# A change to a kernel

A Trainium2 kernel in Tile for eight cores. Each change is traced through the code before it is run; then its result is given, and at the end why.

## The inputs

From the reference program:

~~~python
kernel_name = 'mk_decoder_postln_d1_seqx_r8_a3f4e9'
~~~

The reference program's inputs, by name, type and shape, before any split over the cores:

~~~text
x: bfloat16 [4, 256, 256]
ctx_2048: bfloat16 [4, 256, 256]
L0_attn_Wq1: bfloat16 [256, 128]
L0_attn_Wq2: bfloat16 [128, 512]
L0_attn_Wk1: bfloat16 [256, 128]
L0_attn_Wk2: bfloat16 [128, 512]
L0_attn_Wv: bfloat16 [256, 512]
L0_attn_Wo: bfloat16 [512, 256]
L0_attn_norm_w: bfloat16 [512]
L0_ffn_w_gate: bfloat16 [1024, 256]
L0_ffn_w_up: bfloat16 [1024, 256]
L0_ffn_w_down: bfloat16 [256, 1024]
~~~

## The kernel

This version passes the check below.

~~~python
from contextlib import ExitStack
from concourse import bass, mybir
from concourse.libnrt import (
    TRN2_NUM_CORES_PER_NODE as NODE,
    PhysicalAddress,
    get_dma_mask_from_physical,
    logical_to_physical_core_id,
)
BF = mybir.dt.bfloat16
F32 = mybir.dt.float32
I32 = mybir.dt.int32
ACT = mybir.ActivationFunctionType
ALU = mybir.AluOpType
AX = mybir.AxisListType
ET = mybir.EngineType
DEN_LO, DEN_HI = 2.0**-60, 2.0**60
def input_shard_spec():
    return {
        "x": (("core_a", "core_b"), None, None),
        "ctx_2048": (("core_a", "core_b"), "hbm", None),
        "L0_attn_Wo": (("core_a", "core_b"), None),
        "L0_attn_norm_w": (("core_a", "core_b"),),
        "L0_ffn_w_gate": (("core_a", "core_b", "hbm"), None),
        "L0_ffn_w_up": (("core_a", "core_b", "hbm"), None),
        "L0_ffn_w_down": (None, ("core_a", "core_b", "hbm")),
    }
def gather_plan(node_id_4):
    phys = [logical_to_physical_core_id(lg, node_id_4, trn_type="TRN2") for lg in range(NODE)]
    sends = {}
    for lg, src in enumerate(phys):
        dst = phys[lg - lg % 8]
        sends[src] = (lg % 8, dst, get_dma_mask_from_physical(src, dst))
    return sends
def gather_to_rank0(tc, mine, every, out):
    nc = tc.nc
    rows = out.rearrange("b n d -> (b n) d").rearrange("(r p) d -> p r d", p=128)
    nc.sync.dma_start(out=rows[:, 0, :], in_=mine[:])
    plans = [gather_plan(0), gather_plan(1)]
    sets = ((1, 4), (4, 8))
    totals = []
    for lo, hi in sets:
        n = {
            sum(bin(m).count("1") for r, d, m in plan.values() if d == dst and lo <= r < hi)
            for plan in plans
            for _, dst, _ in plan.values()
        }
        assert len(n) == 1, n
        totals.append(n.pop())
    with tc.collective(replica_groups=[list(range(8))], shared_outs=[e[:] for e in every], sems=2) as cc:
        for arm in tc.SwitchCoreId([ET.Pool], n=NODE if plans[0] == plans[1] else 4 * NODE):
            rank, dst, mask = plans[arm.node_id_4 & 1][arm.pa.phys]
            if rank:
                to = PhysicalAddress.from_phys(dst)
                k = rank >= 4
                cc.remote_dma(
                    every[k][:, rank - sets[k][0], :], mine[:], remote_sem=cc.sems[k],
                    pid=to.pnc, routing_id=to.rid, dma_engine_mask=mask,
                )
            else:
                cc.wait_entry_barrier(synchronizes=[e[:] for e in every])
                for k in range(2):
                    cc.wait_inc(cc.sems[k], totals[k], acquire=[every[k][:]])
    for k, (lo, hi) in enumerate(sets):
        nc.sync.dma_start(out=rows[:, lo:hi, :], in_=every[k][:])
def kernel(tc, ins, outs):
    nc = tc.nc
    stack = ExitStack()
    x, ctx = ins["x"], ins["ctx_2048"]
    out = outs[0]
    with (
        tc.sbuf_pool(name="w", bufs=1) as wp,
        tc.sbuf_pool(name="act", bufs=1) as ap,
        tc.psum_pool(name="pm", bufs=6) as pm,
        tc.psum_pool(name="pw", bufs=1) as pwp,
        tc.manual_schedule(engines={ET.PE, ET.Activation, ET.DVE, ET.Pool}),
    ):
        xs = wp.tile([128, 2, 256], BF, name="xs")
        nc.scalar.preload_act_table_set("sigmoid_and_others")
        def psT(name):
            return pm.tile([128, 1024], BF, name=name, tag="m")
        def psH(name):
            return pm.tile([128, 512], F32, name=name, tag="m")[:, 0:256]
        def psB(name):
            return pm.tile([128, 512], F32, name=name, tag="m")
        cx = wp.tile([128, 256], BF, name="cx")
        wk1 = wp.tile([128, 2, 128], BF, name="wk1")
        wk2 = wp.tile([128, 512], BF, name="wk2")
        wq1 = wp.tile([128, 2, 128], BF, name="wq1")
        wq2 = wp.tile([128, 512], BF, name="wq2")
        wv = wp.tile([128, 2, 512], BF, name="wv")
        wo = wp.tile([128, 256], BF, name="wo")
        nw = wp.tile([128, 1], BF, name="nw")
        wg = wp.tile([128, 256], BF, name="wg")
        wu = wp.tile([128, 256], BF, name="wu")
        wd = wp.tile([128, 2, 128], BF, name="wd")
        ld = nc.sync.dma_start
        nc.gpsimd.dma_start(out=wk1[:], in_=ins["L0_attn_Wk1"].rearrange("(p c) h -> p c h", c=2))
        with nc.allow_non_contiguous_dma(reason="tiny"):
            nc.gpsimd.dma_start(out=nw[:], in_=ins["L0_attn_norm_w"].rearrange("(p t) -> p t", t=1))
        for t in range(2):
            ld(out=xs[:, t, :], in_=x[0][128 * t : 128 * t + 128, :])
        for c in range(2):
            ld(out=wv[:, c, :], in_=ins["L0_attn_Wv"].rearrange("(p c) h -> p c h", c=2)[:, c, :])
            if c == 0:
                ld(out=wk2[:], in_=ins["L0_attn_Wk2"][:, :])
        ld(out=wo[:], in_=ins["L0_attn_Wo"][:, :])
        ld(out=wq1[:], in_=ins["L0_attn_Wq1"].rearrange("(p c) h -> p c h", c=2))
        ld(out=wq2[:], in_=ins["L0_attn_Wq2"][:, :])
        ld(out=wg[:], in_=ins["L0_ffn_w_gate"][:, :])
        ld(out=wu[:], in_=ins["L0_ffn_w_up"][:, :])
        with nc.allow_non_contiguous_dma(reason="column shard"):
            ld(out=wd[:], in_=ins["L0_ffn_w_down"].rearrange("(c p) h -> p c h", p=128))
        for p in (slice(0, 64), slice(64, 128)):
            ld(out=cx[p, :], in_=ctx[0][p, :])
        wz = wp.tile([128, 256], BF, name="wz")
        nc.vector.memset(wz[:], 0.0)
        halfP = nc.tensor.partition_id() % 2
        halfV = nc.vector.partition_id() % 2
        ident = wp.tile([128, 128], BF, name="ident")
        nc.gpsimd.memset(ident[:], 1.0)
        nc.gpsimd.affine_select(
            out=ident[:], in_=ident[:], pattern=[[-1, 128]], compare_op=ALU.is_equal,
            fill=0.0, base=0, channel_multiplier=1,
        )
        halfG = nc.gpsimd.partition_id() % 2
        CM = wp.tile([128, 2, 256], BF, name="CM")
        nc.gpsimd.memset(CM[:], -1.0 / 256)
        for c in range(2):
            nc.gpsimd.tensor_tensor(CM[:, c, c * 128 : c * 128 + 128], CM[:, c, c * 128 : c * 128 + 128], ident[:], op=ALU.add)
        wrm = pwp.tile([128, 1024], F32, name="wrm", tag="w")
        def warm(n, to=wrm[:, 0:256]):
            for _ in range(n):
                nc.tensor.matmul(to, wz[:, 0:128], wz[:], start=True, stop=True)
        warm(4)
        xT = ap.tile([128, 2, 257], BF, name="xT")
        nc.vector.memset(xT[:, :, 0:1], 0.0)
        ones1 = wp.tile([128, 1], BF, name="ones1")
        nc.vector.memset(ones1[:], 1.0)
        onesv = wp.tile([128, 128], BF, name="onesv")
        nc.vector.memset(onesv[:], 1.0 / 256)
        mxp = wp.tile([128, 2, 4, 32], BF, name="mxp")
        nc.vector.memset(mxp[:], 0.0)
        cTo = wp.tile([128, 2, 4, 33], BF, name="cTo")
        nc.vector.memset(cTo[:, :, :, 32:33], 1.0)
        every = [wp.tile([128, 3, 256], BF, name="every0"), wp.tile([128, 4, 256], BF, name="every1")]
        wT = ap.tile([128, 4, 128], BF, name="wT")
        WT = ap.tile([128, 8, 4, 128], BF, name="WT")
        dT = ap.tile([128, 256], BF, name="dT")
        DT = ap.tile([128, 8, 256], BF, name="DT")
        wosO = ap.tile([128, 128], BF, name="wosO")
        wos = ap.tile([128, 4, 256], BF, name="wos")
        agw = stack.enter_context(tc.collective(replica_groups=[list(range(8))], shared_outs=[wos[:], WT[:], DT[:]], sems=8))
        nwf = ap.tile([128, 1], F32, name="nwf")
        nc.gpsimd.tensor_copy(nwf[:], nw[:])
        xsv = xs[:].rearrange("p t (d c) -> p t c d", c=2)
        for t in range(2):
            for c, copy in enumerate((nc.scalar.copy, nc.vector.tensor_copy)):
                ptx = psT("ptx")[:, 0:128]
                nc.tensor.transpose(ptx, xsv[:, t, c, :], ident[:])
                copy(xT[:, c, 1 + 128 * t : 129 + 128 * t], ptx)
        own = bass.ds(halfP * 128 + 1, 128)
        uk = ap.tile([128, 256], BF, name="uk")
        puk = [psH("puk")[:, 0:128] for _ in range(2)]
        for t in range(2):
            for c in range(2):
                nc.tensor.matmul(puk[t], wk1[:, c, :], xT[:, c, 1 + 128 * t : 129 + 128 * t], start=c == 0, stop=c == 1)
        for t in range(2):
            nc.scalar.copy(uk[:, 128 * t : 128 * t + 128], puk[t])
        xd = ap.tile([128, 2, 256], BF, name="xd")
        for c in range(2):
            nc.vector.tensor_sub(xd[:, c, :], xT[:, c, 0:256], xT[:, c, 1:257])
        xg = xs[:, bass.ds(halfG, 1), :].rearrange("p a b -> p (a b)")
        xo = xs[:, bass.ds(halfV, 1), :].rearrange("p a b -> p (a b)")
        stx = ap.tile([128, 6], F32, name="stx")
        mvx = ap.tile([128, 2], F32, name="mvx")
        xc = ap.tile([128, 256], F32, name="xc")
        vxa = ap.tile([128, 1], F32, name="vxa")
        vxb = ap.tile([128, 1], F32, name="vxb")
        stw = ap.tile([128, 6], F32, name="stw")
        mvw = ap.tile([128, 2], F32, name="mvw")
        nc.vector.bn_stats(stx[:], xo)
        nc.vector.bn_aggr(mvx[:], stx[:])
        nc.vector.bn_stats(stw[:], wo[:])
        nc.vector.bn_aggr(mvw[:], stw[:])
        nc.gpsimd.tensor_scalar(wosO[:], wo[:, bass.ds(halfG * 128, 128)], mvw[:, 0:1], nwf[:], op0=ALU.subtract, op1=ALU.mult)
        inc = agw.remote_dma_broadcast_einops(
            wos[:].rearrange("p t (c d) -> p (t c) d", c=2), wosO[:], remote_sem=agw.sems[0], repeat="R p f -> S p R f"
        )
        agw.wait_inc(agw.sems[0], inc, acquire=[wos[:]])
        nc.gpsimd.tensor_scalar(xc[:], xg, mvx[:, 0:1], None, op0=ALU.subtract)
        nc.gpsimd.tensor_scalar(vxa[:], mvx[:, 1:2], 1e-5, 1.0 / 512, op0=ALU.add, op1=ALU.mult)
        nc.gpsimd.tensor_scalar(vxb[:], mvx[:, 1:2], 1e-5, 1e-6, op0=ALU.add, op1=ALU.mult)
        aa = ap.tile([128, 4, 256], F32, name="aa")
        hh = ap.tile([128, 4, 256], BF, name="hh")
        praw, pdv = {}, {}
        def raw(j):
            praw[j] = psH("pr")
            nc.tensor.matmul(praw[j], wk2[:, j * 128 : j * 128 + 128], uk[:], start=True, stop=True)
        def gate1(j):
            nc.scalar.activation(praw[j], praw[j], ACT.Sigmoid)
        def gate2(j):
            nc.scalar.activation(aa[:, j, :], praw[j], ACT.Sigmoid)
        def dv(j, cs=range(2)):
            if 0 in cs:
                pdv[j] = psH("pdv")
            for c in cs:
                nc.tensor.matmul(pdv[j], wv[:, c, j * 128 : j * 128 + 128], xd[:, c, :], start=c == 0, stop=c == 1)
        def scan(j):
            nc.vector.tensor_tensor_scan(hh[:, j, :], pdv[j], aa[:, j, :], 0.0, op0=ALU.add, op1=ALU.mult)
        p0 = [psH("pr")[:, 0:128] for _ in range(2)]
        dv(0, (0,))
        for t in range(2):
            nc.tensor.matmul(p0[t], wk2[:, 0:128], uk[:, 128 * t : 128 * t + 128], start=True, stop=True)
        dv(0, (1,))
        raw(1)
        for p in p0:
            nc.scalar.activation(p, p, ACT.Sigmoid)
        for t, p in enumerate(p0):
            nc.scalar.activation(aa[:, 0, 128 * t : 128 * t + 128], p, ACT.Sigmoid)
        raw(2)
        gate1(1)
        gate1(2)
        gate2(1)
        puq = wrm[:, 512:768]
        for c in range(2):
            nc.tensor.matmul(puq[:, 0:128], wq1[:, c, :], xT[:, c, own], start=c == 0, stop=c == 1)
        uq = ap.tile([128, 128], BF, name="uq")
        raw(3)
        gate2(2)
        gate1(3)
        gate2(3)
        dv(1)
        scan(0)
        nc.vector.tensor_copy(uq[:], puq[:, 0:128])
        dv(2)
        pq = psB("pq")
        for j in range(4):
            nc.tensor.matmul(pq[:, j * 128 : j * 128 + 128], wq2[:, j * 128 : j * 128 + 128], uq[:], start=True, stop=True)
        pv = [psH("pv"), psH("pv")]
        def vh(j):
            o = pv[j // 2][:, j % 2 * 128 : j % 2 * 128 + 128]
            for c in range(2):
                nc.tensor.matmul(o, wv[:, c, j * 128 : j * 128 + 128], xT[:, c, own], start=c == 0, stop=False)
            nc.tensor.matmul(o, ident[:], hh[:, j, bass.ds(halfP * 128, 128)], start=False, stop=True)
        scan(1)
        dv(3)
        vh(0)
        vh(1)
        scan(2)
        sgq = ap.tile([128, 4, 128], BF, name="sgq")
        pqs = ap.tile([128, 2, 128], BF, name="pqs")
        hv = ap.tile([128, 2, 128], BF, name="hv")
        q2 = ap.tile([128, 4, 128], BF, name="q2")
        flat = "p a b -> p (a b)"
        nc.scalar.activation(sgq[:, 0:2].rearrange(flat), pq[:, 0:256], ACT.Sigmoid)
        nc.scalar.copy(pqs[:].rearrange(flat), pq[:, 0:256])
        nc.scalar.activation(sgq[:, 2:4].rearrange(flat), pq[:, 256:512], ACT.Sigmoid)
        nc.scalar.copy(hv[:].rearrange(flat), pv[0])
        nc.scalar.preload_act_table_set("natural_log_exp_and_others")
        nc.gpsimd.tensor_tensor(q2[:, 0:2], sgq[:, 0:2], pqs[:], op=ALU.mult)
        pwg = [psT("pwg")[:, 0:256] for _ in range(2)]
        for k, src in enumerate((wg, wu)):
            for c in range(2):
                nc.tensor.transpose(pwg[k][:, c * 128 : c * 128 + 128], src[:, c * 128 : c * 128 + 128], ident[:])
        scan(3)
        vh(2)
        vh(3)
        nc.vector.tensor_mul(q2[:, 2:4].rearrange(flat), sgq[:, 2:4].rearrange(flat), pq[:, 256:512])
        warm(4)
        oT = ap.tile([128, 4, 128], BF, name="oT")
        sq = ap.tile([128, 4, 128], BF, name="sq")
        py, ps = psH("py"), psH("ps")
        nc.vector.tensor_mul(oT[:, 0:2, :], q2[:, 0:2, :], hv[:])
        for j in (2, 3):
            nc.vector.tensor_mul(oT[:, j, :], q2[:, j, :], pv[1][:, (j - 2) * 128 : (j - 1) * 128])
        nc.vector.tensor_mul(sq[:, 2:4, :], oT[:, 2:4, :], oT[:, 2:4, :])
        nc.gpsimd.tensor_tensor(sq[:, 0:2, :], oT[:, 0:2, :], oT[:, 0:2, :], op=ALU.mult)
        for k in range(2):
            nc.vector.tensor_copy(wT[:, 2 * k : 2 * k + 2, :].rearrange("p a b -> p (a b)"), pwg[k])
        inc = agw.remote_dma_broadcast_einops(
            WT[:].rearrange("p r a b -> p r (a b)"), wT[:].rearrange("p a b -> p (a b)"), remote_sem=agw.sems[1], repeat="R p f -> S p R f"
        )
        agw.wait_inc(agw.sems[1], inc, acquire=[WT[:]])
        for j in range(4):
            nc.tensor.matmul(py, oT[:, j, :], wos[:, j, :], start=j == 0, stop=j == 3)
        for js in ((2, 3), (0, 1)):
            for j in js:
                nc.tensor.matmul(ps[:, 0:1], sq[:, j, :], ones1[:], start=j == 2, stop=j == 1)
        ptc = psT("ptc")
        for c in range(2):
            nc.tensor.transpose(ptc[:, c * 128 : c * 128 + 128], cx[:, c * 128 : c * 128 + 128], ident[:])
        pwd = psH("pwd")
        for c in range(2):
            nc.tensor.matmul(pwd, wd[:, c, :], CM[:, c, :], start=c == 0, stop=c == 1)
        xy = ap.tile([128, 256], BF, name="xy")
        yy = ap.tile([128, 256], BF, name="yy")
        vy = ap.tile([128, 1], F32, name="vy")
        sxy = ap.tile([128, 1], F32, name="sxy")
        e3 = ap.tile([128, 1], F32, name="e3")
        ql = ap.tile([128, 1], F32, name="ql")
        q = ap.tile([128, 1], F32, name="q")
        e2 = ap.tile([128, 1], F32, name="e2")
        seen = ap.tile([1, 1], F32, name="seen")
        r1l = ap.tile([128, 1], F32, name="r1l")
        r1 = ap.tile([128, 1], F32, name="r1")
        warm(9)
        nc.scalar.activation(yy[:], py, ACT.Square, scale=1.0 / 16, accum_out=vy[:])
        nc.scalar.activation(ql[:], ps[:, 0:1], ACT.Ln, bias=1e-6, scale=1.0 / 512)
        nc.scalar.activation(e2[:], ps[:, 0:1], ACT.Identity, bias=vxb[:], scale=vxa[:])
        nc.scalar.activation(q[:], ql[:], ACT.Exp, scale=0.5)
        nc.scalar.copy(seen[:, 0:1], q[0:1, :])
        nc.vector.scalar_tensor_tensor(xy[:], py, 1.0 / 128, xc[:], op0=ALU.mult, op1=ALU.mult, accum_out=sxy[:])
        nc.vector.tensor_add(e3[:], vy[:], e2[:])
        nc.scalar.activation(r1l[:], sxy[:], ACT.Ln, bias=e3[:], scale=q[:])
        nc.scalar.activation(r1[:], r1l[:], ACT.Exp, scale=-0.5)
        nc.scalar.copy(cTo[:, :, :, 0:32], ptc[:, 0:256].rearrange("p (n h c) -> p n h c", n=2, h=4))
        x1p = ap.tile([128, 256], BF, name="x1p")
        nc.vector.scalar_tensor_tensor(x1p[:], xc[:], q[:], py, op0=ALU.mult, op1=ALU.add)
        x1 = ap.tile([128, 256], BF, name="x1")
        for m in range(2):
            nc.vector.tensor_scalar_mul(x1[:, 128 * m : 128 * m + 128], x1p[:, 128 * m : 128 * m + 128], r1[:])
        nc.vector.tensor_copy(dT[:], pwd)
        inc = agw.remote_dma_broadcast_einops(DT[:], dT[:], remote_sem=agw.sems[2], repeat="R p f -> S p R f")
        agw.wait_inc(agw.sems[2], inc, acquire=[DT[:]])
        stack.close()
        for e in every:
            nc.gpsimd.memset(e[:], 0.0)
        sel = wp.tile([128, 128], BF, name="sel")
        nc.gpsimd.memset(sel[:], 0.0)
        for h in range(4):
            nc.gpsimd.memset(sel[32 * h : 32 * h + 1, :], 1.0)
        mine = ap.tile([128, 256], BF, name="mine")
        zs = ap.tile([128, 256], BF, name="zs")
        r3 = ap.tile([128, 1], F32, name="r3")
        x1T = ap.tile([128, 2, 128], BF, name="x1T")
        sc = 1.0 / float(32 ** 0.5)
        def second(pre, nmT, fill):
            main = nmT is None
            fill = fill or (lambda i: None)
            if not main:
                nc.scalar.preload_act_table_set("natural_log_exp_and_others")
            E0 = [ap.tile([128, 256], BF, name=pre + "E0%d" % m) for m in range(2)]
            E12 = ap.tile([128, 1024], BF, name=pre + "E12")
            E3 = ap.tile([128, 512], BF, name=pre + "E3")
            def scores(p, h, m):
                r = slice(32 * h, 32 * h + 32)
                w = m.stop - m.start
                for n in range(2):
                    nc.tensor.matmul(p[:, n * w : n * w + w], cx[r, n * 128 : n * 128 + 128], x1[r, m], start=True, stop=main)
                    if not main:
                        nc.tensor.matmul(p[:, n * w : n * w + w], sel[r, :], nmT[r, m], start=False, stop=True)
            def block(h, n, mc):
                if h == 0:
                    return E0[mc][:, n * 128 : n * 128 + 128]
                lo = n * 256 + mc * 128 + (512 if h == 2 else 0)
                return (E3 if h == 3 else E12)[:, lo : lo + 128]
            for m in range(2):
                pkt = psH(pre + "pkt")
                scores(pkt, 0, slice(128 * m, 128 * m + 128))
                nc.scalar.activation(E0[m][:], pkt, ACT.Exp, scale=sc)
            for h in (1, 2):
                scores(wrm[:, 512 * h - 512 : 512 * h], h, slice(0, 256))
            nc.scalar.activation(E12[:], wrm[:], ACT.Exp, scale=sc)
            pkt = psB(pre + "pkt")
            scores(pkt[:], 3, slice(0, 256))
            nc.scalar.activation(E3[:], pkt[:], ACT.Exp, scale=sc)
            nc.scalar.preload_act_table_set("abs_reciprocal_sqrt_and_small")
            fill(0)
            aT = ap.tile([128, 2, 128], BF, name=pre + "aT")
            aTv = aT[:].rearrange("p k (h c) -> p k h c", h=4)
            rd = ap.tile([128, 4, 2], F32, name=pre + "rd")
            xcT = ap.tile([128, 2, 128], BF, name=pre + "xcT")
            sqT = ap.tile([128, 2, 128], BF, name=pre + "sqT")
            r2 = ap.tile([128, 128], BF, name=pre + "r2")
            x2T = ap.tile([128, 2, 128], BF, name=pre + "x2T")
            b3 = ap.tile([128, 1], F32, name=pre + "b3")
            half = [slice(0, 64), slice(64, 128)]
            def heads(*hs):
                po = {}
                for h in hs:
                    po[h] = psB(pre + "po")[:, 0:66].rearrange("p (k c) -> p k c", k=2)
                    for mc in range(2):
                        for n in range(2):
                            nc.tensor.matmul(po[h][:, mc, :], block(h, n, mc), cTo[:, n, h, :], start=n == 0, stop=n == 1)
                for h in hs:
                    nc.vector.reciprocal(rd[:, h], po[h][:, :, 32])
                for h in hs:
                    nc.vector.tensor_tensor(
                        aTv[:, :, h, :], po[h][:, :, 0:32],
                        rd[:, h].rearrange("p (k o) -> p k o", o=1).to_broadcast([128, 2, 32]), op=ALU.mult)
            def centre(p, a, b):
                off = a // 64 * 64
                for c in range(2):
                    for src in (x1T, aT):
                        for k in range(2):
                            nc.tensor.matmul(p[:, c, a - off : b - off], CM[:, k, c * 128 : c * 128 + 128], src[:, k, a:b], start=src is x1T and k == 0, stop=src is aT and k == 1)
            pa, pb = [psH(pre + "px2")[:, 0:128].rearrange("p (c r) -> p c r", c=2) for _ in range(2)]
            def sums(t):
                pS = psH(pre + "pS")[:, 0:64]
                for c in range(2):
                    nc.tensor.matmul(pS, onesv[:], sqT[:, c, half[t]], start=c == 0, stop=c == 1)
                return pS
            def rstd2(t, pS):
                nc.scalar.activation(r2[:, half[t]], pS, ACT.Abs_reciprocal_sqrt, bias=1e-5)
            def scale2(t):
                nc.vector.tensor_mul(x2T[:, :, half[t]], xcT[:, :, half[t]], r2[:, half[t]].rearrange("p (o r) -> p o r", o=1).to_broadcast([128, 2, 64]))
            heads(0)
            fill(1)
            heads(1, 2)
            heads(3)
            centre(pa, 0, 64)
            centre(pb, 64, 96)
            nc.vector.tensor_copy(xcT[:, :, half[0]], pa)
            centre(pb, 96, 128)
            nc.scalar.activation(sqT[:, :, half[1]], pb, ACT.Square)
            nc.scalar.copy(xcT[:, :, half[1]], pb)
            pu = [psB(pre + "pu"), psB(pre + "pu")]
            def up(t, js):
                for j in js:
                    lo = j % 4 * 128 + half[t].start
                    for c in range(2):
                        nc.tensor.matmul(pu[j // 4][:, lo : lo + 64], WT[:, j, 2 + c, :], xcT[:, c, half[t]], start=c == 0, stop=c == 1)
            up(0, range(0, 4))
            if main:
                cl = ap.tile([128, 8], F32, name="cl")
                ok = ap.tile([128, 8], BF, name="ok")
                rdf = rd[:].rearrange("p a b -> p (a b)")
                nc.vector.tensor_scalar(cl[:], rdf, 1.0 / DEN_HI, 1.0 / DEN_LO, op0=ALU.max, op1=ALU.min)
            nc.vector.tensor_mul(sqT[:, :, half[0]], xcT[:, :, half[0]], xcT[:, :, half[0]])
            if main:
                nc.vector.tensor_tensor(ok[:], cl[:], rdf, op=ALU.is_equal)
            pSa = sums(0)
            rstd2(0, pSa)
            up(0, (4,))
            pSb = sums(1)
            rstd2(1, pSb)
            nc.scalar.preload_act_table_set("silu_and_others")
            scale2(0)
            gd = ap.tile([128, 8, 128], BF, name=pre + "gd")
            us = ap.tile([128, 8, 128], BF, name=pre + "us")
            up(1, range(0, 4))
            up(0, range(5, 8))
            up(1, range(4, 8))
            pS2 = wrm[:, 512:768]
            for c in range(2):
                nc.tensor.matmul(pS2[:, 0:1], sqT[:, c, :], onesv[:, 0:1], start=c == 0, stop=c == 1)
            if main:
                nc.tensor.matmul(pS2[0:1, 8:16], ones1[:], ok[:], start=True, stop=True)
                flf = ap.tile([1, 1], F32, name="flf")
                flag = ap.tile([1, 1], I32, name="flag")
            scale2(1)
            for k in range(2):
                nc.vector.tensor_copy(us[:, 4 * k : 4 * k + 4, :].rearrange("p a b -> p (a b)"), pu[k][:])
                if k == 0:
                    if main:
                        nc.vector.tensor_reduce(flf[:], pS2[0:1, 8:16], axis=AX.X, op=ALU.add)
                    nc.vector.tensor_scalar(b3[:], pS2[:, 0:1], 1e-5, 1e-10, op0=ALU.mult, op1=ALU.add)
            if main:
                nc.vector.tensor_copy(flag[:], flf[:])
            groups = ((0, 1), (2, 3), (4, 5), (6,), (7,))
            for js in groups:
                pg = psB(pre + "pg")[:, 0 : 128 * len(js)]
                for i, j in enumerate(js):
                    for c in range(2):
                        nc.tensor.matmul(pg[:, i * 128 : i * 128 + 128], WT[:, j, c, :], x2T[:, c, :], start=c == 0, stop=c == 1)
                sg = ap.tile([128, 128 * len(js)], BF, name=pre + "sg%d" % js[0])
                nc.scalar.activation(sg[:], pg, ACT.Silu)
                k = slice(js[0], js[-1] + 1)
                nc.vector.tensor_mul(gd[:, k, :].rearrange("p a b -> p (a b)"), sg[:], us[:, k, :].rearrange("p a b -> p (a b)"))
            pz = [psH(pre + "pz")[:, 0:128], wrm[:, 0:128]]
            for t in range(2):
                for c in range(2):
                    nc.tensor.matmul(pz[t], xcT[:, c, :], CM[:, c, t * 128 : t * 128 + 128], start=c == 0, stop=False)
            order = [(t, j) for js in groups[:2] for t in range(2) for j in js]
            order += [(0, 4), (0, 5), (0, 6), (1, 4), (0, 7), (1, 5), (1, 6), (1, 7)]
            for t, j in order:
                nc.tensor.matmul(pz[t], gd[:, j, :], DT[:, j, t * 128 : t * 128 + 128], start=False, stop=j == 7)
            if main:
                good = nc.values_load(flag[0:1, 0:1], min_val=0, max_val=1024, skip_runtime_bounds_check_because="a count of 1024 flags")
            nc.scalar.preload_act_table_set("abs_reciprocal_sqrt_and_small")
            st3 = ap.tile([128, 2, 6], F32, name=pre + "st3")
            mv3 = ap.tile([128, 2], F32, name=pre + "mv3")
            for t in range(2):
                nc.vector.bn_stats(st3[:, t, :], pz[t])
            nc.vector.bn_aggr(mv3[:], st3[:].rearrange("p a b -> p (a b)"))
            nc.scalar.copy(zs[:, 0:128], pz[0])
            nc.vector.tensor_copy(zs[:, 128:256], pz[1])
            nc.scalar.activation(r3[:], mv3[:, 1:2], ACT.Abs_reciprocal_sqrt, bias=b3[:])
            return good if main else None
        wf = []
        def fill(i):
            if i == 0:
                ptx1 = psT("ptx1")
                for c in range(2):
                    nc.tensor.transpose(ptx1[:, c * 128 : c * 128 + 128], x1[:, c * 128 : c * 128 + 128], ident[:])
                nc.vector.tensor_copy(x1T[:].rearrange("p a b -> p (a b)"), ptx1[:, 0:256])
                wf.append(psH("wf"))
                warm(3, wf[0])
            else:
                warm(4, wf[0])
        good = second("s", None, fill)
        for sent in (wosO, wT[:, 0], dT):
            nc.gpsimd.memset(sent[:, 0:1], 0.0)
        with tc.If(good < 1024):
            for h in range(4):
                r = slice(32 * h, 32 * h + 32)
                pqk = psB("pqk")
                for mc in range(2):
                    nc.tensor.matmul(pqk[:, mc * 256 : mc * 256 + 256], x1[r, mc * 128 : mc * 128 + 128], cx[r, :], start=True, stop=True)
                nc.vector.tensor_reduce(mxp[:, :, h, 0], pqk[:].rearrange("p (a b) -> p a b", a=2), axis=AX.X, op=ALU.max, negate=True)
            ptm = psT("ptm")
            for mc in range(2):
                nc.tensor.transpose(ptm[:, mc * 128 : mc * 128 + 128], mxp[:, mc].rearrange("p a b -> p (a b)"), ident[:])
            nmT = ap.tile([128, 256], BF, name="nmT")
            nc.vector.tensor_copy(nmT[:], ptm[:, 0:256])
            second("m", nmT, None)
        nc.vector.tensor_scalar_mul(mine[:], zs[:], r3[:])
        gather_to_rank0(tc, mine, every, out)
~~~

## The check

Each version is built for the chip and then run in the instruction-level simulator with its race detector on. The run must end, and the outputs must be finite and agree with the reference within bounds. A version can fail by a data race, a semaphore race, a deadlock, NaN or inf, wrong values, a read of memory that it has not written, or a refusal by the build. The simulator fills memory that was never written with NaN and refuses most reads of bytes that still belong to an earlier tile. Tile gives a tile its slot at its first write; tiles of one tag take their slots in the order in which the code first writes them, while other ready work may be reordered; a deadlock over slots is found when the kernel is built. The race detector takes semaphore waits and drains, with what follows from them, as order. Queue order serves between TensorE's matmuls and transposes, except in the row-tile case below; on another engine it does not order a compute instruction's write after an earlier compute instruction's read, whatever the distance. It also counts as data races, when nothing orders them, two engines on one PSUM bank and 32-partition quadrant, reads included; two matmuls from different row tiles of one tiling mode into one bank and quadrant; and two Pool instructions in which different Q7 cores both read or both write the same 16 partitions, the cores being counted from each operand's start partition. A wait on an engine's compute instruction covers its earlier compute instructions. Most reads of SBUF or PSUM bytes last written under another tensor's name are refused, padding included.

## Change 1, to the kernel above

~~~diff
--- before.py
+++ after.py
@@ -339,31 +339,32 @@
             fill = fill or (lambda i: None)
             if not main:
                 nc.scalar.preload_act_table_set("natural_log_exp_and_others")
-            E0 = [ap.tile([128, 256], BF, name=pre + "E0%d" % m) for m in range(2)]
-            E12 = ap.tile([128, 1024], BF, name=pre + "E12")
-            E3 = ap.tile([128, 512], BF, name=pre + "E3")
-            def scores(p, h, m):
+            Ea = ap.tile([128, 2, 128], BF, name=pre + "Ea")
+            Eb = ap.tile([128, 2, 3, 128], BF, name=pre + "Eb")
+            E23 = [ap.tile([128, 512], BF, name=pre + "E%d" % h) for h in (2, 3)]
+            def scores(p, h, n, m):
                 r = slice(32 * h, 32 * h + 32)
-                w = m.stop - m.start
+                nc.tensor.matmul(p, cx[r, n * 128 : n * 128 + 128], x1[r, m], start=True, stop=main)
+                if not main:
+                    nc.tensor.matmul(p, sel[r, :], nmT[r, m], start=False, stop=True)
+            def block(h, n, mc):
+                if h < 2:
+                    return Eb[:, h, 2 * mc + n - 1, :] if n or mc else Ea[:, h, :]
+                return E23[h - 2][:, n * 256 + mc * 128 : n * 256 + mc * 128 + 128]
+            pkt = psH(pre + "pkt")
+            for h in range(2):
+                scores(pkt[:, 128 * h : 128 * h + 128], h, 0, slice(0, 128))
+            nc.scalar.activation(Ea[:].rearrange("p h m -> p (h m)"), pkt, ACT.Exp, scale=sc)
+            for i in range(1, 4):
+                for h in range(2):
+                    lo = 384 * h + 128 * i
+                    scores(wrm[:, lo : lo + 128], h, i % 2, slice(i // 2 * 128, i // 2 * 128 + 128))
+            nc.scalar.activation(Eb[:].rearrange("p h i m -> p (h i m)"), wrm[:, 128:896], ACT.Exp, scale=sc)
+            for h in (2, 3):
+                pkt = psB(pre + "pkt")
                 for n in range(2):
-                    nc.tensor.matmul(p[:, n * w : n * w + w], cx[r, n * 128 : n * 128 + 128], x1[r, m], start=True, stop=main)
-                    if not main:
-                        nc.tensor.matmul(p[:, n * w : n * w + w], sel[r, :], nmT[r, m], start=False, stop=True)
-            def block(h, n, mc):
-                if h == 0:
-                    return E0[mc][:, n * 128 : n * 128 + 128]
-                lo = n * 256 + mc * 128 + (512 if h == 2 else 0)
-                return (E3 if h == 3 else E12)[:, lo : lo + 128]
-            for m in range(2):
-                pkt = psH(pre + "pkt")
-                scores(pkt, 0, slice(128 * m, 128 * m + 128))
-                nc.scalar.activation(E0[m][:], pkt, ACT.Exp, scale=sc)
-            for h in (1, 2):
-                scores(wrm[:, 512 * h - 512 : 512 * h], h, slice(0, 256))
-            nc.scalar.activation(E12[:], wrm[:], ACT.Exp, scale=sc)
-            pkt = psB(pre + "pkt")
-            scores(pkt[:], 3, slice(0, 256))
-            nc.scalar.activation(E3[:], pkt[:], ACT.Exp, scale=sc)
+                    scores(pkt[:, 256 * n : 256 * n + 256], h, n, slice(0, 256))
+                nc.scalar.activation(E23[h - 2][:], pkt[:], ACT.Exp, scale=sc)
             nc.scalar.preload_act_table_set("abs_reciprocal_sqrt_and_small")
             fill(0)
             aT = ap.tile([128, 2, 128], BF, name=pre + "aT")
@@ -404,9 +405,9 @@
                 nc.scalar.activation(r2[:, half[t]], pS, ACT.Abs_reciprocal_sqrt, bias=1e-5)
             def scale2(t):
                 nc.vector.tensor_mul(x2T[:, :, half[t]], xcT[:, :, half[t]], r2[:, half[t]].rearrange("p (o r) -> p o r", o=1).to_broadcast([128, 2, 64]))
-            heads(0)
+            heads(0, 1)
             fill(1)
-            heads(1, 2)
+            heads(2)
             heads(3)
             centre(pa, 0, 64)
             centre(pb, 64, 96)
~~~

### Trace

**Step 1. Diff hunks in order.**
- Buffers: `E0` (two tiles of 256), `E12` (1024) and `E3` (512) become `Ea` [128,2,128], `Eb` [128,2,3,128] and `E23` (two tiles of 512), all bf16 in `ap`.
- `scores` changes signature to `(p, h, n, m)` and writes one score block of one key half `n` into `p`.
- `block(h, n, mc)` gets new index formulas.
- First scores group: one `pkt` from `psH` (tag "m") takes heads 0 and 1 with `n` = 0 and queries 0 to 127; one Exp goes to `Ea`.
- Second group: `wrm` columns 128 to 895 take the rest of heads 0 and 1; one Exp goes to `Eb`.
- Third group: heads 2 and 3, each in its own `psB` tile of tag "m"; one Exp each.
- Second hunk: `heads(0)`, `fill(1)`, `heads(1, 2)` becomes `heads(0, 1)`, `fill(1)`, `heads(2)`.

**Step 2. SBUF space.** Before, 2·256 + 1024 + 512 = 2048 elements per partition. Now 256 + 768 + 2·512 = 2048. There is no growth.

**Step 3. Do the block indices match what is written?** The loop uses `i` = 1..3, with `n` = `i % 2` and the query block `i // 2`.
- i=1: n=1, mc=0, columns 128 (h=0) and 512 (h=1).
- i=2: n=0, mc=1, columns 256 and 640.
- i=3: n=1, mc=1, columns 384 and 768.

`Eb` flattens as h·384 + (i−1)·128 against `wrm[:, 128:896]`, so column 384h + 128i lands at `Eb[:, h, i-1]`. `block` reads `2 * mc + n - 1`, which is i−1. For n=mc=0 the expression `n or mc` is 0 and `Ea[:, h, :]` is read, holding head h, n=0, mc=0. For h=2 and h=3, offset `n * 256 + mc * 128` matches `pkt[:, 256 * n : ...]` over 256 queries. The values are right.

**Step 4. Are all bytes read by the Exps written?** `Ea` reads `pkt`, 256 columns, filled by h=0 in 0:128 and h=1 in 128:256. `Eb` reads 128:896, all six blocks of 128 written. Each `E23` reads 512 columns, both halves written. No unwritten byte is read.

**Step 5. Tag "m" slots (six).** Main call, in write order: pkt, pkt, pkt, ptx1, wf, po0, po1, po2, po3, pa, pb. The count of `pkt` tiles was three before (two from `psH`, one from `psB`) and is three now. `wf` is last written in `fill(1)`, after po0 and po1. If the slots are taken in turn, po1 needs the seventh slot, the first `pkt`'s, released by the `Ea` Exp, which needs nothing later; po2 takes the second `pkt`, released by its Exp, and po3 the third; pa takes ptx1's slot, read by the `x1T` copy; and pb takes wf's slot after `fill(1)`, which stands earlier in the PE program. No cycle forms.

**Step 6. Row tiles in the `wrm` group.** `scores` uses `r = slice(32 * h, 32 * h + 32)` for both `cx[r, ...]` and `x1[r, m]`, so K is 32 and the row tile is 32h. The output has 128 partitions, all four quadrants. A bank is 512 fp32 columns. Does any `wrm` bank get two row tiles? h=0 writes columns 128, 256 and 384, ending at 511, all bank 0. h=1 writes 512, 640 and 768, all bank 1. Each bank has one row tile, although the loop alternates h. Before, bank 0 held h=1 alone and bank 1 held h=2 alone. The third group also has one head per bank. These places close.

**Step 7. Row tiles in the first group.** The lines are:

`pkt = psH(pre + "pkt")`
`for h in range(2):`
`    scores(pkt[:, 128 * h : 128 * h + 128], h, 0, slice(0, 128))`

`psH` returns `[:, 0:256]` of one [128, 512] F32 tile, which is 2 KiB, one bank.
- h=0: `cx[0:32, 0:128]` and `x1[0:32, 0:128]`, row tile 0, output bank columns 0 to 127.
- h=1: `cx[32:64, 0:128]` and `x1[32:64, 0:128]`, row tile 32, output columns 128 to 255 of the same bank.

Both outputs cover partitions 0 to 127, so all four quadrants coincide. Both are 32-row by 128-column tiles, the same tiling mode. Disjoint columns do not help: the Trainium skill, on PSUM, says different row tiles may not access one bank at the same time and that software must order them, with the collision error measured from four fp32 columns up. Here there are 128 columns each.

**Step 8. Does anything order those two matmuls?** The operands of the second, `cx` and the rows of `x1` for queries 0 to 127, are produced by the same instructions as those of the first: the `cx` loads and the `x1[:, 0:128]` write on VectorE. Any wait on them is already met by the first matmul and says nothing of its completion. No other engine's instruction stands between them. The single Exp comes after both, and ScalarE reads only then. What remains is TensorE queue order. The Trainium skill on TensorE says matmuls in different row groups run concurrently, starting about 4 ns apart, so the first is still streaming its 128 columns when the second starts. Tile gives two TensorE instructions queue order only, which does not serve across row tiles. The check counts exactly this pair as a data race.

**Step 9. What kept the earlier code clear?** It gave each head its own bank: head 0 in its two `pkt` tiles, head 1 in `wrm` bank 0, head 2 in bank 1, and head 3 in its own `pkt`. The change removes that separation for the first `pkt` only.

**Step 10. Remaining places.** In the fallback call (`main` false) each score adds `sel[r, :]` against `nmT[r, m]` at the same row tile, with start then no start, back to back. h=1's `start=True` clears bits of h=0's finished block, which is not added to again, so values hold; the same row-tile clash exists there. `heads(0, 1)` reads `Ea` and `Eb`, both written by earlier Exps, and Tile supplies the waits. `pz[1]`, `wrm[:, 0:128]`, follows the `Eb` Exp through the data chain. The [128, 768] Exp across two banks spans less than the [128, 1024] one it replaces.

**Step 11. Weighing.** Indexing, space, slots and coverage hold. The one fault is in the first scores group of the main call, which runs on every execution: heads 0 and 1 write one PSUM bank from row tiles 0 and 32 with nothing between them. The arithmetic would come out finite and right if the writes did not clash, so the race detector should be the first to object. The forecast is a data race, a PSUM bank conflict between two matmuls.

Verdict before the run: it fails with a data race (chance of passing: 4 in 100).

### Result

The version failed with a data race.

~~~text
concourse.bass_interp.WorkerRaceCondition: Worker process crashed during simulation: 1 (exit code 1), 3 (exit code 1), 4 (exit code 1), 5 (exit code 1), 6 (exit code 1), 7 (exit code 1), 8 (exit code 1)
Worker 1 raised bass_rust.PsumBankConflict: PSUM bank conflict (core 0): PE WRITE(spkt_383) and the earlier PE WRITE(spkt_383) both use PSUM bank 5, partitions 0-31, and nothing orders them: the earlier instruction is PE instruction #146 and engine PE is only synchronized with PE instructions through #118. PSUM collision: two Tensor Engine matmuls from different row tiles (stationary operands at SBUF partitions 0 and 32, tiling mode 32x128) write the same PSUM bank quadrant (partitions 0-127 and 0-127) without ordering. The PE array runs different row tiles of one tiling mode concurrently; on  [cut]
Prior Instruction I-384 :  PE Matmult wait:S[DVE_88]>=30 out=[dt.float32@spkt_383_set:[[512, 128], [1, 128]]] in=[dt.bfloat16@x1_361_set:[[256, 32], [1, 128]], dt.bfloat16@cx_110_set:[[256, 32], [1, 128]]] start_tensor_calc=True stop_tensor_calc=True tile_size=(32, 128) tile_position=(0, 0) ldweights=False  layer=timed_kernel
Current Instruction I-385 :  PE Matmult out=[dt.float32@spkt_383_set+128:[[512, 128], [1, 128]]] in=[dt.bfloat16@x1_361_set+8192:[[256, 32], [1, 128]], dt.bfloat16@cx_110_set+8192:[[256, 32], [1, 128]]] start_tensor_calc=True stop_tensor_calc=True tile_size=(32, 128) tile_position=(32, 0) ldweights=False  update:S[PE_88]+=11 layer=timed_kernel
Prior Instruction Traceback:
File "kernel.py", line 502, in kernel
good = second("s", None, fill)
File "kernel.py", line 356, in second
scores(pkt[:, 128 * h : 128 * h + 128], h, 0, slice(0, 128))
File "kernel.py", line 347, in scores
nc.tensor.matmul(p, cx[r, n * 128 : n * 128 + 128], x1[r, m], start=Tru
~~~

## Trying a fix

Step 7 found it: I-384 and I-385 are heads 0 and 1 writing `spkt_383`, bank 5, at `tile_position` (0, 0) and (32, 0). PE is synchronized only through #118, short of #146. Each head needs its own bank, as `wrm` already gives them.

~~~diff
--- before.py
+++ after.py
@@ -352,8 +352,8 @@
                     return Eb[:, h, 2 * mc + n - 1, :] if n or mc else Ea[:, h, :]
                 return E23[h - 2][:, n * 256 + mc * 128 : n * 256 + mc * 128 + 128]
-            pkt = psH(pre + "pkt")
             for h in range(2):
-                scores(pkt[:, 128 * h : 128 * h + 128], h, 0, slice(0, 128))
-            nc.scalar.activation(Ea[:].rearrange("p h m -> p (h m)"), pkt, ACT.Exp, scale=sc)
+                pkt = psH(pre + "pkt")[:, 0:128]
+                scores(pkt, h, 0, slice(0, 128))
+                nc.scalar.activation(Ea[:, h, :], pkt, ACT.Exp, scale=sc)
             for i in range(1, 4):
                 for h in range(2):
~~~

Two live `pkt` tiles occupy two banks, so heads 0 and 1 no longer meet, in the fallback call too. The new risk is a fourth `pkt` of tag "m": four with `ptx1` and `wf` fill six slots, and `po` of heads 0 and 1 reuse slots freed by the `Ea` Exps. Later, if the slots are taken in turn, `pb` takes the slot of `wf` after `fill(1)`, so no cycle appears. A race hidden behind the first conflict is the remaining doubt. Chance of passing: 90 in 100.

The patched version passed the check.

The run confirms that one bank per head removes the conflict, and that six slots of tag "m" suffice with a fourth `pkt`. The patch cures the fault and adds no wait between the two heads; it gives up the single Exp over both, for two of 128 columns. The fallback shares the mended lines, but the pass does not show that its arm ran. The patched version was not run on a chip.

## Why change 1 failed

The deciding rule stands in the check and in the Trainium skill on PSUM: different row tiles of one tiling mode may not write one bank and quadrant unordered, and disjoint columns do not help. One bank per head protected these lines before the change.

The fault is real on a chip: the skill reports error 1004 measured for such writes at four or more fp32 columns, and here each has 128.

The trace in hindsight. The forecast of the failure was right, and steps 7 and 8 decide it. Step 5 is wrong in its words "the seventh slot": tag "m" has six slots, and by the step's own list (three `pkt`, `ptx1`, `wf`, po0, po1) po1 is the seventh tile, which comes back to the first `pkt`'s slot if the slots are taken in turn. Its conclusion that no cycle forms stands, because a deadlock over slots is found at the build and the failing version reached the simulator. Step 10's claim that the fallback clashes too follows from the same lines, but no run tested it. The failing run stopped before it could test the index and coverage claims of steps 3 and 4; the patched version keeps those layouts of `Ea`, `Eb` and `E23`, and its pass bears the claims out for the main call.

To carry over. When matmuls whose operands span fewer than 128 rows are regrouped so that several outputs share a PSUM bank, list the row tile, the bank and the quadrants of each output. Writes from two row tiles of one tiling mode into one bank and quadrant need an order other than the TensorE queue, whatever their columns.
